# Reworked first-stage weight product (summed outer taps, correction on GPSIMD) and a later place in the turn for the boundary side work

A Trainium2 kernel in Tile, reviewed for correctness before it was run.

## The reference

~~~python
import numpy as np
import jax
import jax.numpy as jnp
def _softmax(x, axis=-1):
    return jax.nn.softmax(x, axis=axis)
def _gelu(x):
    return jax.nn.gelu(x, approximate=True)
def _silu(x):
    return jax.nn.silu(x)
def _sigmoid(x):
    return jax.nn.sigmoid(x)
def _layernorm(x, axis=-1, eps=1e-05):
    m = jnp.mean(x, axis=axis, keepdims=True)
    v = jnp.var(x, axis=axis, keepdims=True)
    return (x - m) / jnp.sqrt(v + eps)
def _scatter_add(tgt, idx, src, axis=0):
    return tgt.at[idx].add(src)
def _segment_sum(src, seg, n):
    return jax.ops.segment_sum(src, seg, n)
kernel_name = 'mk_cond_resid_d1_seqx_r4_586c96'
def setup_inputs(seed: int=0):
    np.random.seed(seed)
    _w = jnp.asarray
    def _rec_inputs():
        import jax
        import jax.numpy as jnp
        _rk = jax.random.key(seed)
        x = -0.0003929 + 0.9999 * jax.random.normal(jax.random.fold_in(_rk, 1), (128, 64, 1024), jnp.float32)
        _lenS = 64 - jax.random.randint(jax.random.fold_in(_rk, 7), (128,), 0, max(1, 64 // 4) + 1, jnp.int32)
        _lenS2 = 64 - jax.random.randint(jax.random.fold_in(_rk, 8), (128,), 0, max(1, 64 // 4) + 1, jnp.int32)
        cond_512 = 0.00782532 + 1.00527 * jax.random.normal(jax.random.fold_in(_rk, 11), (128, 128), jnp.float32)
        return (x, cond_512)
    x, cond_512 = _rec_inputs()
    def _L0_cond_setup():
        import jax, jax.numpy as jnp
        from jax import lax
        import numpy as np
        CIN, COUT, K, STYLE_DIM = (64, 64, 3, 128)
        N_LAYERS = 4
        TYPES = ('same', 'upsample', 'same', 'downsample')
        SCALE = 1.0 / float(np.sqrt(CIN * K ** 2))
        EPS = 1e-08
        _BK = np.array([1.0, 3.0, 3.0, 1.0], dtype=np.float32)
        BLUR_K = _BK / _BK.sum()
        def _blur(x, kern, pad):
            B, C, _ = x.shape
            xp = jnp.pad(x, ((0, 0), (0, 0), (pad[0], pad[1])))
            w = jnp.broadcast_to(kern.astype(x.dtype)[None, None, :], (C, 1, kern.shape[0]))
            return lax.conv_general_dilated(xp, w, (1,), 'VALID', feature_group_count=C, dimension_numbers=('NCH', 'OIH', 'NCH'))
        def _conv_same(x, w):
            p = (K - 1) // 2
            return lax.conv_general_dilated(x[None], w, (1,), [(p, p)], dimension_numbers=('NCH', 'OIH', 'NCH'))[0]
        def _conv_down(x, w):
            return lax.conv_general_dilated(x[None], w, (2,), 'VALID', dimension_numbers=('NCH', 'OIH', 'NCH'))[0]
        def _conv_up(x, w_t):
            return lax.conv_transpose(x[None], w_t, (2,), 'VALID', dimension_numbers=('NCH', 'IOH', 'NCH'), transpose_kernel=True)[0]
        def _layer(x, style, w, b, mw, mb, typ):
            s = style @ mw.T + mb
            weight = SCALE * w * s[:, None, :, None]
            demod = lax.rsqrt(jnp.sum(weight * weight, axis=(2, 3)) + EPS)
            weight = weight * demod[:, :, None, None]
            blur_k = jnp.asarray(BLUR_K)
            if typ == 'same':
                out = jax.vmap(_conv_same)(x, weight) + b[None, :, None]
            elif typ == 'upsample':
                out = jax.vmap(_conv_up)(x, weight.transpose(0, 2, 1, 3)) + b[None, :, None]
                out = _blur(out, 2.0 * blur_k, (1, 1))
            elif typ == 'downsample':
                xb = _blur(x, blur_k, (2, 2))
                out = jax.vmap(_conv_down)(xb, weight) + b[None, :, None]
            else:
                raise NotImplementedError(typ)
            return out
        key = jax.random.key(seed)
        ks = jax.random.split(key, 6)
        B, L = (16, 1024)
        return {'x': jax.random.normal(ks[0], (B, CIN, L), dtype=jnp.float32), 'style': jax.random.normal(ks[1], (B, STYLE_DIM), dtype=jnp.float32), 'weights': jax.random.normal(ks[2], (N_LAYERS, COUT, CIN, K), dtype=jnp.float32), 'biases': jax.random.normal(ks[3], (N_LAYERS, COUT), dtype=jnp.float32) * 0.1, 'mod_w': jax.random.normal(ks[4], (N_LAYERS, CIN, STYLE_DIM), dtype=jnp.float32) / np.sqrt(STYLE_DIM), 'mod_b': 1.0 + 0.1 * jax.random.normal(ks[5], (N_LAYERS, CIN), dtype=jnp.float32)}
    _L0_cond_all = _L0_cond_setup()
    _L0_cond_in = {k: v for k, v in _L0_cond_all.items() if k in ('weights', 'biases', 'mod_w', 'mod_b')}
    del _L0_cond_all
    return {'x': x, 'cond_512': cond_512, 'L0_cond_weights': _L0_cond_in['weights'], 'L0_cond_biases': _L0_cond_in['biases'], 'L0_cond_mod_w': _L0_cond_in['mod_w'], 'L0_cond_mod_b': _L0_cond_in['mod_b']}
def reference(x, cond_512, L0_cond_weights, L0_cond_biases, L0_cond_mod_w, L0_cond_mod_b):
    import jax
    import jax.numpy as jnp
    def _L0_cond_ref(x, style, weights, biases, mod_w, mod_b):
        import jax, jax.numpy as jnp
        from jax import lax
        import numpy as np
        CIN, COUT, K, STYLE_DIM = (64, 64, 3, 128)
        N_LAYERS = 4
        TYPES = ('same', 'upsample', 'same', 'downsample')
        SCALE = 1.0 / float(np.sqrt(CIN * K ** 2))
        EPS = 1e-08
        _BK = np.array([1.0, 3.0, 3.0, 1.0], dtype=np.float32)
        BLUR_K = _BK / _BK.sum()
        def _blur(x, kern, pad):
            B, C, _ = x.shape
            xp = jnp.pad(x, ((0, 0), (0, 0), (pad[0], pad[1])))
            w = jnp.broadcast_to(kern.astype(x.dtype)[None, None, :], (C, 1, kern.shape[0]))
            return lax.conv_general_dilated(xp, w, (1,), 'VALID', feature_group_count=C, dimension_numbers=('NCH', 'OIH', 'NCH'))
        def _conv_same(x, w):
            p = (K - 1) // 2
            return lax.conv_general_dilated(x[None], w, (1,), [(p, p)], dimension_numbers=('NCH', 'OIH', 'NCH'))[0]
        def _conv_down(x, w):
            return lax.conv_general_dilated(x[None], w, (2,), 'VALID', dimension_numbers=('NCH', 'OIH', 'NCH'))[0]
        def _conv_up(x, w_t):
            return lax.conv_transpose(x[None], w_t, (2,), 'VALID', dimension_numbers=('NCH', 'IOH', 'NCH'), transpose_kernel=True)[0]
        def _layer(x, style, w, b, mw, mb, typ):
            s = style @ mw.T + mb
            weight = SCALE * w * s[:, None, :, None]
            demod = lax.rsqrt(jnp.sum(weight * weight, axis=(2, 3)) + EPS)
            weight = weight * demod[:, :, None, None]
            blur_k = jnp.asarray(BLUR_K)
            if typ == 'same':
                out = jax.vmap(_conv_same)(x, weight) + b[None, :, None]
            elif typ == 'upsample':
                out = jax.vmap(_conv_up)(x, weight.transpose(0, 2, 1, 3)) + b[None, :, None]
                out = _blur(out, 2.0 * blur_k, (1, 1))
            elif typ == 'downsample':
                xb = _blur(x, blur_k, (2, 2))
                out = jax.vmap(_conv_down)(xb, weight) + b[None, :, None]
            else:
                raise NotImplementedError(typ)
            return out
        out = x
        for i, typ in enumerate(TYPES):
            out = _layer(out, style, weights[i], biases[i], mod_w[i], mod_b[i], typ)
        return out
    x = x + _L0_cond_ref(x, cond_512, L0_cond_weights, L0_cond_biases, L0_cond_mod_w, L0_cond_mod_b)
    return x
_drawn_inputs = setup_inputs
def setup_inputs(seed=0):
    import zlib
    import numpy as np
    out = dict(_drawn_inputs(seed))
    spreads = {}
    factors = {}
    for name, (base, spread) in spreads.items():
        noise = np.random.default_rng([zlib.crc32(name.encode()), seed]).standard_normal(out[name].shape)
        drawn = base * np.exp(spread * noise) if base else spread * noise
        out[name] = jnp.asarray(drawn.astype(out[name].dtype))
    for name, factor in factors.items():
        out[name] = (out[name] * factor).astype(out[name].dtype)
    return out
~~~

## The kernel before

This version passed the check below.

Parts that the change does not touch are left out, as marked.

~~~python
from contextlib import ExitStack
import concourse.bass as bass
import concourse.tile as tile
from concourse import mybir
from concourse._compat import with_exitstack
F32 = mybir.dt.float32
AF = mybir.ActivationFunctionType
ALU = mybir.AluOpType
PSUM = bass.MemoryType.PSUM
NL = 4
C = 64
K = 3
EPS = 1e-8
SCALE = 1.0 / float((C * K**2) ** 0.5)
BLUR2 = [x / 32.0 for x in (1.0, 6.0, 15.0, 20.0, 15.0, 6.0, 1.0)]
@with_exitstack
def kernel_body(
    ctx: ExitStack,
    tc: tile.TileContext,
    x: bass.AP,
    x_ends: bass.AP,
    params_s: bass.AP,
# ... lines 23 to 25 left out
):
    nc = tc.nc
    NP, P, NXC = x.shape
    B = 2 * NP
    NQ = B // 4
    HB = B // 2
    NT = 9
    T, Bo = slice(0, C), slice(C, P)
    HALF = (T, Bo)
    nc_v, nc_a, nc_g = nc.vector, nc.scalar, nc.gpsimd
    ctx.enter_context(tc.manual_schedule())
    const = ctx.enter_context(tc.tile_pool(name="const", bufs=1))
    setup = ctx.enter_context(tc.tile_pool(name="setup", bufs=2))
    wd_pool = ctx.enter_context(tc.tile_pool(name="wd_pool", bufs=4))
    s_pool = ctx.enter_context(tc.tile_pool(name="s_pool", bufs=4))
    r_pool = ctx.enter_context(tc.tile_pool(name="r_pool", bufs=2))
    wf_pool = ctx.enter_context(tc.tile_pool(name="wf_pool", bufs=3))
    tpool = ctx.enter_context(tc.tile_pool(name="tpool", bufs=2))
    mpool = ctx.enter_context(tc.tile_pool(name="mpool", bufs=1))
    gpool = ctx.enter_context(tc.tile_pool(name="gpool", bufs=1))
    opool = ctx.enter_context(tc.tile_pool(name="opool", bufs=2))
    ps_conv = ctx.enter_context(tc.tile_pool(name="ps_conv", bufs=2, space=PSUM))
    ps_w = ctx.enter_context(tc.tile_pool(name="ps_w", bufs=1, space=PSUM))
    ps_y = ctx.enter_context(tc.tile_pool(name="ps_y", bufs=1, space=PSUM))
    NM = 2 * C
    N1 = 16
    PS = NM + N1 + 2 * NL
    par_s = const.tile([P, PS + NM + B - N1], F32, name="par_s")
    KC = K * C
    par = const.tile([P, 8 * KC + C], F32, name="par")
# ... lines 56 to 75 left out
    wio = {2: weights(0), 3: weights(cuts[1]), 0: weights(cuts[2]), 1: weights(cuts[2] + KC)}
    woi = {2: weights(cuts[1] + KC), 0: weights(cuts[2] + 2 * KC), 1: weights(cuts[2] + 3 * KC)}
    NX = 2
    PL = NXC // 3
    Xs = [const.tile([P, 2, NXC], F32, name=f"X{i}") for i in range(NX)]
# ... lines 81 to 85 left out
    one = const.tile([P, 1], F32, name="one")
    eps = const.tile([P, 1], F32, name="eps")
    Z = const.tile([P, 384], F32, name="Z")
    E = const.tile([P, NT, C], F32, name="E")
    w1s = const.tile([P, K + 1, K, C], F32, name="w1s")
# ... lines 91 to 96 left out
    Xe = const.tile([P, B, 8], F32, name="Xe")
    def unit(pool, name):
        if pool is ps_w:
            return [pool.tile([P, 512], F32, tag=f"u{r}", name=f"{name}_{r}") for r in range(2)]
        t = pool.tile([P, 2, 512], F32, tag="u", name=name)
        return [t[:, r, :] for r in range(2)]
    NB = 340
    Y = ps_y.tile([P, 2, 512], F32, name="Y")
    def zeros_to_y(sets, n, start=True):
        for i in range(sets):
            rows = HALF[i % 2]
            for cols in HALF:
                nc.tensor.matmul(
# ... lines 110 to 112 left out
                    start=start,
                    stop=True,
                    skip_group_check=not start,
                )
    sc, ssq, var, dm, nw = (
        const.tile([P, NL, B], F32, name=n) for n in ("sc", "ssq", "var", "dm", "nw")
    )
    wsq = const.tile([P, NL, K, C], F32, name="wsq")
    q2 = const.tile([P, NL, C], F32, name="q2")
    mbs = const.tile([P, NL], F32, name="mbs")
# ... lines 123 to 125 left out
    def mod_matmul(bs, ps, ls=range(NL)):
        for l in ls:
            for cols in HALF:
                nc.tensor.matmul(
                    by_layer(ps, bs)[cols, l], mwT(l), styT(bs), start=True, stop=True
                )
    def mod_scale(bs, src, ls):
# ... lines 133 to 143 left out
    def q2_sum(ls):
        nc_v.tensor_add(q2[T, ls], wsq[T, ls, 0, :], wsq[T, ls, 1, :])
        nc_v.tensor_add(q2[T, ls], q2[T, ls], wsq[T, ls, 2, :])
    def var_matmul(bs, ps, ls=range(NL), start=True):
        for l in ls:
            first = start if isinstance(start, bool) else l == start[0]
            for cols in HALF:
                nc.tensor.matmul(
# ... lines 152 to 154 left out
                    start=first,
                    stop=True,
                    skip_group_check=not first,
                )
    def var_root(bs, src, ls=slice(0, NL), dst=None, eng=nc_a):
        src = by_layer(src, bs)[:, ls]
        dst = dm[:, ls, bs] if dst is None else dst
        nc_a.activation(dst, src, AF.Abs_reciprocal_sqrt, bias=eps)
        if eng is nc_a:
            nc_a.activation(var[:, ls, bs], src, AF.Identity, bias=eps)
        else:
            eng.tensor_scalar(var[:, ls, bs], src, EPS, None, op0=ALU.add)
    d2 = const.tile([P, 16], F32, name="d2")
    n2 = const.tile([P, 16], F32, name="n2")
# ... lines 169 to 177 left out
    ALT, ODD, DOWN = slice(0, 4, 2), slice(1, 4, 2), (slice(3, 4), slice(1, 2))
    tA, tB, tC, t0, t0b, t0c, t3, td, tb = (
        const.tile([P, NQ, 2], F32, name=n) for n in ("tA", "tB", "tC", "t0", "t0b", "t0c", "t3", "td", "tb")
    )
    def table(eng, t, bs, upper, lower, src, mul):
        qs = slice(bs.start // 4, bs.stop // 4)
        for rows, sel in ((T, upper), (Bo, lower)):
            sel = sel if isinstance(sel, tuple) else (sel,)
            n = 2 // len(sel)
            for i, s in enumerate(sel):
                v = src.rearrange("c (q s) -> c q s", s=4)[rows, :, s]
                dst = t[rows, qs, n * i : n * (i + 1)]
                if isinstance(mul, float):
                    eng.tensor_scalar_mul(dst, v, mul)
                else:
                    m = mul.rearrange("c (q s) -> c q s", s=4)[rows, :, s]
                    eng.tensor_mul(dst, v, m)
    def table_A(bs, d):
        table(nc_v, tA, bs, slice(0, 4, 3), slice(1, 3), sc[:, 3, bs], d)
# ... lines 197 to 200 left out
    def table_0_kinds():
        for t, f in ((t0b, 1.0 / 3.0), (t0c, -2.0)):
            nc_g.tensor_scalar_mul(t, t0, f)
    def table_C(bs, eng=nc_g):
        table(eng, tC, bs, slice(0, 2), slice(2, 4), dm[:, 1, bs], dm[:, 0, bs])
    def table_3(bs):
        table(nc_g, t3, bs, ALT, ODD, dm[:, 3, bs], var[:, 3, bs])
        table(nc_g, td, bs, slice(0, 2), slice(2, 4), dm[:, 3, bs], 1.0)
    def table_b(bs):
        table(nc_g, tb, bs, slice(0, 2), slice(2, 4), oc[:, bs], 1.0)
    def blur_scale(ks):
        for i in ks:
            nc_a.activation(w1s[:, i], w1r, AF.Copy, scale=BLUR2[i])
    def blur_matmul(ps, ks):
        n = len(BLUR2)
        plan = [[], []]
        for b in range(n):
            for r, (lo, hi) in enumerate(((0, 5), (5, NT))):
                i, j = max(lo, b), min(hi, b + K)
                if i < j:
                    plan[r].append((b, i, j, lo))
        plan[1].reverse()
        for k in ks:
            for r, rows in enumerate(HALF):
                if k >= len(plan[r]):
                    continue
                b, i, j, lo = plan[r][k]
                for cols in HALF:
                    nc.tensor.matmul(
                        ps[r][cols, C * (i - lo) : C * (j - lo)],
                        idn[rows],
                        w1s[rows, min(b, n - 1 - b), i - b : j - b],
                        start=False,
                        stop=(k == len(plan[r]) - 1),
                        skip_group_check=True,
                    )
    def blur_copy(ps, engs):
        for r, (i, j) in enumerate(((0, 5), (5, NT))):
            dst, src = E[:, i:j].rearrange("c e i -> c (e i)"), ps[r][:, : (j - i) * C]
            if engs[r] is nc_a:
                nc_a.copy(dst, src)
            else:
                engs[r].tensor_copy(dst, src)
    w3 = wio[3]
    Wq = {}
    chain = {}
    def scaled_copy(eng, dst, src, f):
        if eng is nc_a:
            nc_a.activation(dst, src, AF.Copy, scale=f)
        else:
            eng.tensor_scalar(dst, src, f, None, op0=ALU.mult)
    w3x = const.tile([P, 5, C], F32, name="w3x")
    w2n = const.tile([P, 2, C], F32, name="w2n")
    En = const.tile([P, 4, C], F32, name="En")
    def split_weights():
        nc_g.tensor_copy(w3x[:, :K], w3)
        nc_g.tensor_add(w3x[:, K:], w3[:, : K - 1], w3[:, 1:])
        nc_g.tensor_add(w2n, woi[2][:, : K - 1], woi[2][:, 1:])
        nc_g.tensor_scalar_mul(w2n, w2n, -1.0)
    def negated_taps():
        nc_g.tensor_scalar_mul(En, E[:, 1:8:2], -1.0)
    DIRECT = 3
    def scale3(q, engs=(nc_a, nc_a)):
        wd = []
        src = w3 if q < DIRECT else w3x
        n = src.shape[1]
        for j in range(2):
            t = wd_pool.tile([P, 5, C], F32, tag="wd", name=f"wd{q}_{j}")
            scaled_copy(engs[j], t[:, :n], src, tA[:, q, j : j + 1])
            wd.append(t)
        chain[q] = wd
    def tap_matmul(ps, wd, at, n, weight, taps, first=False, last=False):
        for r, rows in enumerate(HALF):
            for c, cols in enumerate(HALF):
                nc.tensor.matmul(
                    ps[r][cols, at * C : (at + n) * C],
                    weight[rows],
                    wd[c if r == 0 else 1 - c][rows, taps],
                    start=first,
                    stop=last,
                    skip_group_check=True,
                )
    def s_tiles(q):
        t = s_pool.tile([P, 2, 8, C], F32, tag="S", name=f"S{q}")
        return [t[:, r] for r in range(2)], t
    def flat(t):
        return t.rearrange("c a o -> c (a o)")
    EVEN = slice(0, K, 2)
    plain = set()
    def stage1(q, pool=None, engs=(nc_a, nc_a), between=None):
        wd = chain[q]
        ps = unit(pool or ps_w, f"psS{q}")
        plain.add(q)
        for k in range(K):
            tap_matmul(ps, wd, k, K, woi[2][:, k, :], slice(0, K), first=k == 0, last=k == K - 1)
        if between:
            between()
        st, _ = s_tiles(q)
        for r in range(2):
            scaled_copy(engs[r], flat(st[r][:, 2:7]), ps[r][:, : 5 * C], tB[:, q, r : r + 1])
        chain[q] = st
        return ps
    def stage1_a(q, ps=None):
        ps = ps or unit(ps_w, f"psS{q}")
        wd = chain[q]
        tap_matmul(ps, wd, 3, 2, woi[2][:, 0, :], EVEN, first=True)
        tap_matmul(ps, wd, 4, 2, woi[2][:, 2, :], EVEN)
        tap_matmul(ps, wd, 2, 1, woi[2][:, 1, :], slice(1, 2))
        st, t = s_tiles(q)
        for r in range(2):
            src = ps[r][:, 2 * C : 6 * C].rearrange("c (a o) -> c a o", o=C)
            scaled_copy(nc_a, st[r][:, 0:7:2], src, tB[:, q, r : r + 1])
        chain[q] = wd, ps, st, t
    def stage1_b(q, eng=nc_v):
        wd, ps, st, t = chain[q]
        tap_matmul(ps, wd, 3, 1, w2n[:, 0, :], slice(3, 4))
        tap_matmul(ps, wd, 5, 1, w2n[:, 1, :], slice(4, 5), last=True)
        for r in range(2):
            at = slice(3, 6, 1 if eng is nc_v else 2)
            sums = blocks(ps, at)[r]
            n = sums.shape[1]
            p1 = st[r][:, 0:1, :].to_broadcast([P, n, C])
            nc_v.scalar_tensor_tensor(
                st[r][:, at, :], sums, tB[:, q, r : r + 1], p1, op0=ALU.mult, op1=ALU.add
            )
        if eng is not nc_v:
            eng.tensor_add(t[:, :, 4], t[:, :, 4], t[:, :, 0])
        chain[q] = st
        whole[q] = t
    SHARED = 5, 6
    pshare = const.tile([P, 2, 2, C], F32, name="pshare")
    whole, shared_ps = {}, {}
    later = wsq.rearrange("c l k o -> c (l k) o")
    Ed, Wd = later[:, :6], later[:, 6:8]
    def tap_differences():
        d = Ed[:, :4].rearrange("c (a b) o -> c a b o", a=2)
        for b in range(2):
            nc_g.tensor_sub(d[:, :, b], E[:, 4 * b : 4 * b + 5 : 4], E[:, 2:7:4])
        nc_g.tensor_sub(Ed[:, 4:], En[:, 1:4:2], En[:, 2:3].to_broadcast([P, 2, C]))
    def share_sums(q):
        t = whole[q]
        nc_v.tensor_add(t[:, :, 1:8:6], t[:, :, 2:4], t[:, :, 4:6])
    def chain_matmul(dst, weight, st, slots, last=False):
        for r, rows in enumerate(HALF):
            for c, cols in enumerate(HALF):
                nc.tensor.matmul(
                    dst[r][cols],
                    weight[rows],
                    st[c if r == 0 else 1 - c][rows, slots, :],
                    start=False,
                    stop=last,
                    skip_group_check=True,
                )
    def share(q, ps):
        p12, p34 = (blocks(ps, slice(i, i + 1)) for i in SHARED)
        chain_matmul(p12, E[:, 2], chain[q], slice(1, 2))
        chain_matmul(p34, E[:, 6], chain[q], slice(1, 2))
        chain_matmul(p34, En[:, 2], chain[q], slice(7, 8))
    def share_out(q, ps):
        for r, src in enumerate(blocks(ps, slice(SHARED[0], SHARED[1] + 1))):
            nc_a.copy(pshare[:, r], src)
    def share_copy(q):
        ps = unit(ps_w, f"psR{q}")
        for r in range(2):
            nc_a.copy(
                ps[r][:, 2 * C : 6 * C].rearrange("c (a b o) -> c a b o", a=2, b=2),
                pshare[:, r, :, None, :].to_broadcast([P, 2, 2, C]),
            )
        shared_ps[q] = ps
    def stage2_rest(q):
        ps = shared_ps.pop(q)
        block = lambda i, n=1: [b[:, (i + 1) * C : (i + 1 + n) * C] for b in ps]
        apart = [b[:, C : 5 * C].rearrange("c (a b o) -> c a b o", a=2, b=2)[:, :, 0] for b in ps]
        plan = (
# ... lines 375 to 392 left out
    def stage2(q, pool=None, engs=(nc_a, nc_a), between=None):
        st = chain[q]
        shared = q in shared_ps
        ps = stage2_rest(q) if shared else unit(pool or ps_w, f"psR{q}")
        for n, e in enumerate(() if shared else (-2, -1, 0, 1, 2, 3, 4, 5, 6)):
            if e % 2 == 0:
# ... lines 399 to 402 left out
            for r, rows in enumerate(HALF):
                for c, cols in enumerate(HALF):
                    src = st[c if r == 0 else 1 - c]
                    nc.tensor.matmul(
# ... lines 407 to 410 left out
                        stop=(n == 8),
                        skip_group_check=True,
                    )
        if between:
            between()
        t = r_pool.tile([P, 2, 10, C], F32, tag="R", name=f"R{q}")
# ... lines 417 to 420 left out
    TAPS = slice(0, 9, 3), slice(1, 9, 3), slice(2, 9, 3)
    def tap(kind, g):
        return K * g + kind
    def new_w(q):
        Wq[q] = (
            wf_pool.tile([P, 9, 2, C], F32, tag="Wf", name=f"Wf{q}"),
            wf_pool.tile([P, 3, K, 2, C], F32, tag="H", name=f"H{q}"),
        )
    def tap_shares():
        nc_g.tensor_sub(Wd[:, 0], woi[0][:, 0, :], woi[0][:, 1, :])
        nc_g.tensor_sub(Wd[:, 1], woi[0][:, 2, :], woi[0][:, 1, :])
    def blocks(ps, at):
        return [b.rearrange("c (a o) -> c a o", o=C)[:, at, :] for b in ps]
    def same_row(dst, weight, t, slots, first=False, last=False):
        for r, rows in enumerate(HALF):
            for c, cols in enumerate(HALF):
                nc.tensor.matmul(
# ... lines 438 to 441 left out
                    stop=last,
                    skip_group_check=True,
                )
    def w_by_group(q, r):
        return Wq[q][0][:, :, r].rearrange("c (g k) o -> c g k o", k=K)
    def stage3_out(q, ps, kinds, engs=(nc_a, nc_a)):
        for r in range(2):
# ... lines 449 to 451 left out
            scaled_copy(engs[r], dst, src, t0[:, q, r : r + 1])
    def r_sums(q, eng):
        t = chain[q]
        for r in (slice(0, 2),) if eng is nc_v else PAIR:
            eng.tensor_add(t[:, r, 7:10], t[:, r, 0:6:2], t[:, r, 1:7:2])
    shared_w = {}
    def stage3_b(q, ps, ahead):
        new_w(q)
        t = chain[q]
        plan = (
            (slice(3, 4), w0s[1][:, 2, :], slice(5, 6)),
            (slice(3, 4), w0s[1][:, 1, :], slice(6, 7)),
            (slice(4, 5), w0s[2][:, 2, :], slice(6, 7)),
            (slice(0, 3), woi[0][:, 1, :], slice(7, 10)),
        )
        for i, (at, weight, slots) in enumerate(plan):
            if ahead and i == len(plan) - 1:
                share(ahead, ps)
            same_row(blocks(ps, at), weight, t, slots, i == 0, i == len(plan) - 1)
        pw = shared_w[q] = unit(ps_w, f"psW{q}")
        same_row(blocks(pw, slice(0, 1)), woi[0][:, 0, :], t, slice(0, 1))
        for r in range(2):
            src = ps[r][:, : K * C].rearrange("c (a o) -> c a o", o=C)
# ... lines 475 to 480 left out
    def stage3_a(q):
        t, pw = chain[q], shared_w.pop(q)
        plan = (
            (slice(1, 6, 2), Wd[:, 0], slice(1, 6, 2)),
            (slice(2, 7, 2), Wd[:, 1], slice(0, 5, 2)),
            (slice(2, 7, 2), woi[0][:, 0, :], slice(2, 7, 2)),
            (slice(3, 6, 2), woi[0][:, 2, :], slice(1, 4, 2)),
        )
        for i, (at, weight, slots) in enumerate(plan):
# ... lines 490 to 494 left out
    def stage3(q, part, pool=None, engs=(nc_a, nc_a)):
        t = chain[q]
        ps = unit(pool or ps_w, f"psW{q}_{part}")
        if part == 0:
            new_w(q)
# ... lines 500 to 522 left out
    def residual(q, made):
        W = Wq[q][0]
# ... lines 525 to 533 left out
    def taps(q):
        W, H_ = Wq[q]
# ... lines 536 to 548 left out
    NJ = NB + 2
    Ts = {}
    Gs = {}
    A = {}
    SLOT = {0: ("T04", 0), 4: ("T04", 1), 1: ("T12", 0), 2: ("T12", 1), 3: ("T3", 0)}
    BOTH_PAIRS = slice(0, 2)
    PAIR = slice(0, 1), slice(1, 2)
# ... lines 556 to 558 left out
    def t_tile(q, tag):
        if (q, tag) not in Ts:
            Ts[q, tag] = tpool.tile([P, 2, 1 + (tag != "T3"), PL], F32, tag=tag, name=f"{tag}_{q}")
        return Ts[q, tag]
    def g_tile(q):
        if q not in Gs:
            Gs[q] = gpool.tile([P, 2, 3 * PL], F32, tag="G", name=f"G{q}")
# ... lines 566 to 574 left out
    def in_g2(q, pairs=BOTH_PAIRS):
        if q < NQ:
            X, g = g_tile(q)
            sum_of(plane(g, 2, pairs), plane(X, 3, pairs), 0.5, plane(X, 2, pairs), ALU.subtract)
    def in1(q, eng):
        if q < NQ:
            t, g = t_tile(q, "T12"), Gs[q]
            eng.tensor_add(t[:, :, 0, :NJ], plane(g, 2), plane(g, 1))
    def in2(q, eng):
        if q < NQ:
            t, g = t_tile(q, "T12"), Gs[q]
            eng.tensor_sub(t[:, :, 1, :NJ], plane(g, 2), plane(g, 1))
    def in04(q, pairs=BOTH_PAIRS):
        if q < NQ:
# ... lines 589 to 594 left out
    def product(q, m, ps, groups=range(K)):
        W, H_ = Wq[q]
        tag, i = SLOT[m]
        for g in groups:
            for s, rows in enumerate(HALF):
                for c, cols in enumerate(HALF):
# ... lines 601 to 604 left out
                    nc.tensor.matmul(
                        ps[s][cols, :NB],
                        w,
                        Ts[q, tag][rows, c, i, g : g + NB],
                        start=(g == 0 and m == 3),
                        stop=(g == K - 1),
                        skip_group_check=True,
                    )
    def m_tile(tag, q, bufs=1):
        return mpool.tile([P, 2, NB], F32, tag=tag, name=f"{tag}_{q}", bufs=bufs)
# ... lines 615 to 622 left out
    def open_a(q):
        A[q] = ps_conv.tile([P, 2, 512], F32, tag="u", name=f"psA{q}")
        return banks(q)
    def conv3(q, pool=None):
        if pool:
            A[q] = unit(pool, f"psA{q}")
        elif q not in A:
            open_a(q)
        product(q, 3, banks(q))
# ... lines 632 to 635 left out
    def conv1(q, *groups):
        product(q, 1, banks(q), groups or range(K))
    def sum1(q):
        y1w[q] = m_tile("y1", q, 2)
        for s, a in parts(q):
            sum_of(y1w[q][:, s], a, 2.0, m3c[q][:, s])
    def conv2(q, *groups):
        product(q, 2, banks(q), groups or range(K))
    def sum2(q, steps=(0, 1), wide=True):
        if 0 in steps:
            m3 = m3c.pop(q)
# ... lines 647 to 651 left out
    def conv4(q, *groups):
        product(q, 4, Y_banks, groups or range(K))
    def conv0(q, *groups):
        product(q, 0, banks(q), groups)
    os = {}
    def output(q, i, s, eng=nc_a):
        if q not in os:
            os[q] = opool.tile([P, 2, K, NB], F32, tag="o", name=f"o{q}")
        d3, add = td[:, q, s : s + 1], tb[:, q, s : s + 1]
        src = (banks(q)[s][:, :NB], y1w[q][:, s], Y[:, s, :NB])[i]
        dst = os[q][:, s, i]
        if eng is nc_a:
            nc_a.activation(dst, src, AF.Identity, bias=add, scale=d3)
        else:
            eng.tensor_scalar(dst, src, d3, add, op0=ALU.mult, op1=ALU.add)
    def store(q, s, planes=slice(0, K), queue=nc.sync):
        queue.dma_start(
# ... lines 669 to 671 left out
    raw = const.tile([P, 512], F32, name="raw")
    WIDE = 6
# ... lines 674 to 680 left out
    a1, b1s, c0f, c2f, Da, oc = (
        const.tile([P, B], F32, name=n) for n in ("a1", "b1s", "c0f", "c2f", "Da", "oc")
    )
    wsum = const.tile([P, 3, C], F32, name="wsum")
    cc = [const.tile([P, B], F32, name=f"cc{l}") for l in range(2)]
    def weight_sums(*layers):
        for i in layers:
            w = (woi[1], wio[2], wio[3])[i]
            nc_g.tensor_add(wsum[:, i, :], w[:, 0, :], w[:, 1, :])
            nc_g.tensor_add(wsum[:, i, :], wsum[:, i, :], w[:, 2, :])
    w0s = [woi[0]] + [const.tile([P, K, C], F32, name=f"w0s{i}") for i in range(2)]
    idn3 = const.tile([P, C], F32, name="idn3")
    x3 = const.tile([P, 2, C], F32, name="x3")
    def scaled_weights():
        for t, f in zip(w0s[1:], (1.0 / 3.0, -2.0)):
            nc_g.tensor_scalar_mul(t, woi[0], f)
        nc_g.tensor_scalar_mul(idn3, idn, 1.0 / 3.0)
    def vector_a1(bs):
# ... lines 699 to 710 left out
    def const_matmul(l, bs, ps):
        src = c0f if l == 0 else cc[l - 1]
        for cols in HALF:
            nc.tensor.matmul(
                ps[cols, : bs.stop - bs.start], wsum[T, l, :], src[T, bs], start=True, stop=True
            )
    def const_of(l, bs):
# ... lines 718 to 722 left out
    def const_first(l, bs):
        src = c0f if l == 0 else cc[l - 1]
        for cols in HALF:
            nc.tensor.matmul(
# ... lines 727 to 729 left out
                start=False,
                stop=True,
                skip_group_check=True,
            )
    def const_rest(l, bs, src):
# ... lines 735 to 744 left out
    Xm = const.tile([P, B, 8], F32, name="Xm")
    Xs0 = [Xm[:, :HB], Xm[:, HB:]]
    a0, c0, a2, c2 = (const.tile([P, HB], F32, name=n) for n in ("a0", "c0", "a2", "c2"))
    g1 = const.tile([P, 6, C], F32, name="g1")
    Ye = [const.tile([P, HB, 8], F32, name=f"Ye{s}") for s in range(2)]
    Ue = [const.tile([P, HB, 11], F32, name=f"Ue{s}") for s in range(2)]
    Ve = [const.tile([P, HB, 12], F32, name=f"Ve{s}") for s in range(2)]
    Oe = const.tile([P, B, 3], F32, name="Oe")
# ... lines 753 to 776 left out
    def setup1(part):
        blurred(g1, woi[1], 0.25, 0.75, part)
    def setup3():
        for rows, bs in ((T, slice(0, HB)), (Bo, slice(HB, B))):
            nc_v.tensor_copy(a2[rows], Da[rows, bs])
            nc_v.tensor_copy(c2[rows], c2f[rows, bs])
    def ends_matmul(ps, n, taps, weight, moving, wide=WIDE):
        for i in reversed(range(taps)):
# ... lines 785 to 787 left out
            for r, rows in enumerate(HALF):
                for c, cols in enumerate(HALF):
                    dst = ps[r][cols, : HB * w].rearrange("c (b j) -> c b j", j=w)
                    nc.tensor.matmul(
# ... lines 792 to 795 left out
                        stop=(i == 0),
                        skip_group_check=True,
                    )
    def ends0(ps):
# ... lines 800 to 882 left out
    PART = slice(0, 16), slice(16, 32), slice(32, B)
    pm = [unit(ps_conv, f"psM{i}") for i in range(2)]
    BOTH = nc_a, nc_v
    LATER = slice(PART[0].stop, B)
# ... lines 887 to 923 left out
    stage1(0, None, BOTH, rest_of_var)
    in_g01(0, PAIR[0])
    scale3(1)
    scale3(2)
    def rest_of_scales():
        var_root(first, pm[0][1], eng=nc_v)
        var_newton(first)
        table_C(first, nc_v)
    stage2(0, None, BOTH, rest_of_scales)
    mod_matmul(LATER, pm[1][1], (2, 3))
    nc_a.copy(raw[:, :n_later], pm[1][1][:, :n_later])
    for of in (vector_c0, vector_a1, vector_b1, table_3, vector_Da, vector_c2):
        of(first)
    weight_sums(1, 2)
    stage1(1, ps_conv)
    in_g01(0, PAIR[1])
    in3(0)
    nc_v.memset(Xs[1][:, :, 0:1], 0.0)
    load(1)
    stage3(0, 0, None, BOTH)
    stage3(0, 1, ps_conv, BOTH)
    const_first(0, first)
    stage1(2)
    combine_a(0)
    const_rest(0, first, const_of(0, first))
    in_g2(0)
    load(NX)
    split_weights()
    in1(0, nc_v)
    combine_b(0)
    in2(0, nc_v)
    stage2(1, ps_conv)
    conv3(0)
    copy_m3(0)
    const_first(1, first)
    const_rest(1, first, const_of(1, first))
    in3(1)
    stage3(1, 0)
    mod_by_layer(LATER, raw, sc, AF.Identity)
    conv1(0)
    const_first(2, first)
    sum1(0)
    in04(0)
    const_rest(2, first, const_of(2, first))
    table_b(first)
    for of in (table_B, vector_a1, table_0, vector_b1, vector_c2):
        of(PART[1])
    negated_taps()
    stage3(1, 1)
    mod_by_layer(LATER, raw, ssq, AF.Square)
    scale3(3)
    conv2(0)
    REST = PART[2]
    SLOTS = {
        10: (ends0, 6, rest0),
        14: (ends1(0), 5, lambda: rest1(0)),
        15: (ends1(1), 4, lambda: rest1(1)),
        19: (ends2, 8, rest2),
    }
    def high(n):
        return Y[:, 1, NB + 4 : NB + 4 + n]
    SMALL = {
        1: (0, PART[1]),
        2: (1, PART[1]),
        3: (2, PART[1]),
        4: (0, REST),
        5: (1, REST),
        6: (2, REST),
    }
    def small(q):
        l, bs = SMALL[q]
        dst = high(bs.stop - bs.start)
        src = c0f if l == 0 else cc[l - 1]
        for cols in HALF:
            nc.tensor.matmul(
                dst[cols], wsum[T, l, :], src[T, bs], start=False, stop=True, skip_group_check=True
            )
    def small_rest(q):
        l, bs = SMALL[q]
        const_rest(l, bs, high(bs.stop - bs.start))
    def layers(i, j):
        return REST, slice(i, j)
    EXTRA = {
        (1, 1): lambda: (small_rest(1), tap_shares()),
        (2, 1): lambda: (small_rest(2), var_root(REST, Y[:, 0])),
        (2, 2): lambda: (table_B(REST), vector_a1(REST)),
        (3, 0): lambda: (var_newton(*layers(2, 3)), var_newton(*layers(0, 2))),
        (3, 1): lambda: (table_A(REST, dm[:, 2, REST]), small_rest(3)),
        (3, 2): lambda: (
            table_b(PART[1]),
            (table_0(REST), table_0_kinds()),
            vector_b1(REST),
            vector_c0(REST),
        ),
    }
    TABLES = {
        4: lambda: (table_C(REST), vector_c2(REST), vector_Da(REST), tap_differences()),
        5: lambda: table_3(REST),
        6: zeros,
    }
    SIDE = {
        4: lambda: var_newton(*layers(3, 4)),
        5: lambda: small_rest(4),
        6: lambda: small_rest(5),
        7: lambda: (small_rest(6), table_b(REST)),
        8: lambda: setup_x(0),
        9: lambda: setup_x(1),
        10: setup0,
        11: lambda: add0(0),
        12: lambda: add0(1),
        13: lambda: setup1(0),
        15: setup3,
        16: lambda: rest1_bias(0),
        17: lambda: rest1_bias(1),
        18: lambda: (rest1_edges(0), rest1_edges(1)),
        20: lambda: add2(0),
        21: lambda: add2(1),
        22: lambda: blur_side(0, 0),
        23: lambda: blur_side(1, 0),
        24: lambda: blur_side(0, 1),
        25: lambda: blur_side(1, 1),
        26: lambda: blur_side(0, 2),
        27: lambda: blur_side(1, 2),
    }
    LATE = {13: lambda: setup1(1)}
    def extra(*at):
        EXTRA.get(at, lambda: None)()
    def side(work, q):
        work.get(q, lambda: None)()
    AHEAD = 3
    FIRST = AHEAD + 1
    def sharing(q):
        return FIRST < q < NQ - 4
    def late(q):
        return AHEAD <= q < NQ - 2
    def outputs(q, i):
        for r in range(2):
            output(q, i, r)
            if late(q):
                store(q, r, slice(i, i + 1))
    def early_turn(q):
        n, c, s = q + 1, q + 2, q + 3 + (q >= AHEAD)
        twice = q == AHEAD
        if q == 1:
            nc.sync.dma_start(Xe, x_ends)
        stage2(c)
        sum2(q, wide=False)
        if q == 0:
            in_g01(n)
        if q == 1:
            in_g2(n)
            load(n + NX)
        combine_a(n)
        combine_b(n)
        if q == 0:
            in_g2(n)
            load(n + NX)
        conv4(q)
        if q == 0:
            var_matmul(PART[1], var_of(PART[1]), start=False)
            var_root(PART[1], var_of(PART[1]))
            var_newton(PART[1])
            table_A(PART[1], dm[:, 2, PART[1]])
            for of in (table_C, vector_c0, table_3, vector_Da):
                of(PART[1])
        if q < 2:
            in1(n, nc_v)
            in2(n, nc_v)
        for i in range(2):
            output(q, 2, i)
        if late(q):
            for i in range(2):
                store(q, i, slice(2, K))
        stage3(c, 0)
        conv3(n)
        copy_m3(n)
        extra(q, 0)
        if q in SMALL:
            l, bs = SMALL[q]
# ... lines 1103 to 1121 left out
        if q > 1:
            in_g2(c)
            if not late(q):
                load(c + NX)
        extra(q, 1)
# ... lines 1127 to 1153 left out
            scale3(s + 2)
        conv2(n, 1, 2)
        for i in range(2):
            store(q, i, slice(0, 1 if late(q) else K))
    def turn_of(q):
        n, c, s = q + 1, q + 2, q + 4
        entry = q == FIRST
        stage2(c)
        if not entry:
            identity(n)
            if s < NQ:
                scale3(s)
        if entry:
            sum2(q, wide=False)
            conv4(q)
            combine_a(n)
            r_sums(c, nc_v)
        else:
            conv2(q)
            r_sums(c, nc_g)
            sum2(q)
            in2(n, nc_g)
        side(TABLES, q)
        for i in range(3):
            load(c + 1, slice(i, i + 1))
        stage3_b(c, open_a(n), c + 1 if sharing(q) else 0)
        if entry:
            conv0(q, 0, 1)
        else:
            combine_a(n, True)
            conv4(q)
        stage3_a(c)
        combine_b(n)
        conv3(n)
        copy_m3(n)
        if entry:
            outputs(q, 2)
        else:
            conv0(q, 0)
        if s < NQ:
            stage1_a(s)
        if not entry:
            outputs(q, 2)
        in04(n)
        in_g2(c)
        if not entry:
            in_g01(c)
        side(SIDE, q)
        if q in SMALL:
            l, bs = SMALL[q]
            nc_v.memset(high(bs.stop - bs.start), 0.0)
        conv0(q, *((2,) if entry else (1, 2)))
        if entry:
            conv1(n, 0, 1)
            outputs(q, 1)
        if s < NQ:
            stage1_b(s)
        if sharing(q + 1):
            share_sums(s)
        if entry:
            in_g01(c)
        if sharing(q):
            share_copy(c + 1)
        if not entry:
            outputs(q, 1)
        outputs(q, 0)
        if q in SLOTS:
            matmuls, width, rest = SLOTS[q]
            conv1(n, 0, 1)
            slot(matmuls, width, Y_banks)
            rest()
        if s == NQ:
            slot(ends3, 3, unit(ps_w, "psE"), 3)
            rest3()
        if q in SMALL:
            small(q)
        conv1(n, *((2,) if entry or q in SLOTS else range(K)))
        sum1(n)
        in3(c)
        side(LATE, q)
        if s == NQ:
            in04(c)
        in1(c, nc_g)
    for q in range(FIRST):
        early_turn(q)
    for q in range(FIRST, NQ - 3):
        turn_of(q)
    q, n, c = NQ - 3, NQ - 2, NQ - 1
    stage2(c)
    conv2(q)
    in2(n, nc_g)
    stage3(c, 0)
    sum2(q, (0,), False)
    combine_a(n)
    sum2(q, (1,))
    conv4(q)
    combine_b(n)
    conv3(n)
    outputs(q, 2)
    copy_m3(n)
    in_g01(c)
    in_g2(c)
    in3(c)
    stage3(c, 1)
    conv0(q, 0)
    conv1(n)
    outputs(q, 1)
    sum1(n)
    combine_a(c)
    combine_b(c, (0,))
    conv0(q, 1, 2)
    outputs(q, 0)
    conv2(n)
    sum2(n, (0,), False)
    combine_b(c, (1,))
    in1(c, nc_v)
    sum2(n, (1,))
    combine_b(c, (2,))
    in2(c, nc_v)
    q, n = NQ - 2, NQ - 1
    conv3(n)
    copy_m3(n)
    conv4(q, 0, 1)
    for i in range(2):
        output(q, 1, i)
    conv1(n)
    sum1(n)
# ... lines 1281 to 1299 left out
    conv4(q)
    for i, (eng, queue) in enumerate(zip(BOTH, (nc.sync, nc_a))):
        output(q, 2, i, eng)
        store(q, i, slice(2, K), queue)
    conv0(q, *range(K))
    for i, (eng, queue) in enumerate(zip(BOTH, (nc_a, nc.sync))):
        output(q, 0, i, eng)
        store(q, i, slice(0, 1), queue)
def kernel(x, cond_512, L0_cond_weights, L0_cond_biases, L0_cond_mod_w, L0_cond_mod_b):
# ... lines 1309 to 1315 left out
    B, _, L = x.shape
# ... lines 1317 to 1320 left out
    NBL = 170
    PL = 2 * NBL + 4
# ... lines 1323 to 1364 left out
    for name, a in ins.items():
        a = np.ascontiguousarray(a)
        arrays[f"in_{name}"] = a
        args.append(
            nc.dram_tensor(f"in_{name}", a.shape, mybir.dt.from_np(a.dtype), kind="ExternalInput").ap()
        )
    for i, shape in enumerate(([B // 4, 2 * C, 2, 6 * NBL], [2 * C, B * 3])):
        args.append(nc.dram_tensor(f"out_{i}", shape, F32, kind="ExternalOutput").ap())
# ... lines 1373 to 1381 left out
~~~

## The change

The product of the last two layers' three-tap weights already gets its odd positions from products of summed taps; this version treats the middle position the same way. One matmul of (w0+w2) with (d0+d2) replaces the two cross products, and the outer products are subtracted afterwards on GPSIMD, so TensorE streams fewer columns. A sixth block in `w3x` and a new tile `w2o` hold the summed taps. From turn 8 the boundary side work of turns without a slot of matmuls moves to the end of the turn, off the path of the main work.

~~~diff
--- before.py
+++ after.py
@@ -248,25 +248,29 @@
         if eng is nc_a:
             nc_a.activation(dst, src, AF.Copy, scale=f)
         else:
             eng.tensor_scalar(dst, src, f, None, op0=ALU.mult)
-    w3x = const.tile([P, 5, C], F32, name="w3x")
+    w3x = const.tile([P, 6, C], F32, name="w3x")
     w2n = const.tile([P, 2, C], F32, name="w2n")
     En = const.tile([P, 4, C], F32, name="En")
     def split_weights():
         nc_g.tensor_copy(w3x[:, :K], w3)
-        nc_g.tensor_add(w3x[:, K:], w3[:, : K - 1], w3[:, 1:])
+        nc_g.tensor_add(w3x[:, K : K + 2], w3[:, : K - 1], w3[:, 1:])
         nc_g.tensor_add(w2n, woi[2][:, : K - 1], woi[2][:, 1:])
         nc_g.tensor_scalar_mul(w2n, w2n, -1.0)
+    w2o = const.tile([P, C], F32, name="w2o")
+    def outer_taps():
+        nc_g.tensor_add(w3x[:, K + 2], w3[:, 0], w3[:, 2])
+        nc_g.tensor_add(w2o, woi[2][:, 0], woi[2][:, 2])
     def negated_taps():
         nc_g.tensor_scalar_mul(En, E[:, 1:8:2], -1.0)
     DIRECT = 3
     def scale3(q, engs=(nc_a, nc_a)):
         wd = []
         src = w3 if q < DIRECT else w3x
         n = src.shape[1]
         for j in range(2):
-            t = wd_pool.tile([P, 5, C], F32, tag="wd", name=f"wd{q}_{j}")
+            t = wd_pool.tile([P, 6, C], F32, tag="wd", name=f"wd{q}_{j}")
             scaled_copy(engs[j], t[:, :n], src, tA[:, q, j : j + 1])
             wd.append(t)
         chain[q] = wd
     def tap_matmul(ps, wd, at, n, weight, taps, first=False, last=False):
@@ -302,11 +306,12 @@
         return ps
     def stage1_a(q, ps=None):
         ps = ps or unit(ps_w, f"psS{q}")
         wd = chain[q]
-        tap_matmul(ps, wd, 3, 2, woi[2][:, 0, :], EVEN, first=True)
-        tap_matmul(ps, wd, 4, 2, woi[2][:, 2, :], EVEN)
-        tap_matmul(ps, wd, 2, 1, woi[2][:, 1, :], slice(1, 2))
+        for n, k in enumerate((1, 0, 2)):
+            at = (3, 2, 5)[k]
+            tap_matmul(ps, wd, at, 1, woi[2][:, k, :], slice(k, k + 1), first=n == 0)
+        tap_matmul(ps, wd, 4, 1, w2o, slice(5, 6))
         st, t = s_tiles(q)
         for r in range(2):
             src = ps[r][:, 2 * C : 6 * C].rearrange("c (a o) -> c a o", o=C)
             scaled_copy(nc_a, st[r][:, 0:7:2], src, tB[:, q, r : r + 1])
@@ -323,9 +328,13 @@
             nc_v.scalar_tensor_tensor(
                 st[r][:, at, :], sums, tB[:, q, r : r + 1], p1, op0=ALU.mult, op1=ALU.add
             )
         if eng is not nc_v:
-            eng.tensor_add(t[:, :, 4], t[:, :, 4], t[:, :, 0])
+            eng.tensor_sub(t[:, :, 1:8:6], t[:, :, 0:5:4], t[:, :, 2:7:4])
+            eng.tensor_add(t[:, :, 4], t[:, :, 1], t[:, :, 7])
+        else:
+            nc_g.tensor_add(t[:, :, 1], t[:, :, 2], t[:, :, 6])
+            nc_g.tensor_sub(t[:, :, 4], t[:, :, 4], t[:, :, 1])
         chain[q] = st
         whole[q] = t
     SHARED = 5, 6
     pshare = const.tile([P, 2, 2, C], F32, name="pshare")
@@ -967,8 +976,9 @@
     const_rest(2, first, const_of(2, first))
     table_b(first)
     for of in (table_B, vector_a1, table_0, vector_b1, vector_c2):
         of(PART[1])
+    outer_taps()
     negated_taps()
     stage3(1, 1)
     mod_by_layer(LATER, raw, ssq, AF.Square)
     scale3(3)
@@ -1051,8 +1061,9 @@
     def side(work, q):
         work.get(q, lambda: None)()
     AHEAD = 3
     FIRST = AHEAD + 1
+    SPREAD = 8
     def sharing(q):
         return FIRST < q < NQ - 4
     def late(q):
         return AHEAD <= q < NQ - 2
@@ -1197,9 +1208,10 @@
         in04(n)
         in_g2(c)
         if not entry:
             in_g01(c)
-        side(SIDE, q)
+        if q < SPREAD or q in SLOTS:
+            side(SIDE, q)
         if q in SMALL:
             l, bs = SMALL[q]
             nc_v.memset(high(bs.stop - bs.start), 0.0)
         conv0(q, *((2,) if entry else (1, 2)))
@@ -1229,8 +1241,10 @@
             small(q)
         conv1(n, *((2,) if entry or q in SLOTS else range(K)))
         sum1(n)
         in3(c)
+        if q >= SPREAD and q not in SLOTS:
+            side(SIDE, q)
         side(LATE, q)
         if s == NQ:
             in04(c)
         in1(c, nc_g)
~~~

## The check

The check is the build for the chip, then a run in the instruction-level simulator with its race detector on. The run must end, and the outputs must be finite and agree with the reference within bounds. The ways it can end:

A. it passes
B. a data race: two accesses to the same memory (SBUF, PSUM or DRAM) that nothing orders, a PSUM bank conflict among them
C. a semaphore race: a wait that different increments can meet, or an increment or clear that is not ordered with a wait and can change what the wait sees
D. deadlock or hang: instructions wait on each other for ever, whether the build finds the cycle, the simulator stops, or the run times out
E. NaN or inf turns up in an output or on the way
F. wrong values: finite, but they differ from the reference by more than the check allows
G. a read of memory that was never written or still holds another tile's data, or an access out of bounds
H. the build refuses the kernel: no space, an operand or instruction that the hardware rules do not allow, or a check of the builder such as low-precision accumulation
I. the chip stops the program with an error

## The review, before the run

**Algebra.** Write M=w1d1, P0=w0d0, P4=w2d2 and O=(w0+w2)(d0+d2). The loop over `(1, 0, 2)` with `at = (3, 2, 5)[k]` puts M in block 2, P0 in block 3 and P4 in block 5. The `w2o` matmul puts O in block 4. The copy to `st[r][:, 0:7:2]` gives slot 0=M, 2=P0, 4=O, 6=P4, all times `tB`. The wanted middle value is O−P0−P4+M.
- Vector path: the `scalar_tensor_tensor` over blocks 3 to 5 leaves O+M in slot 4. GPSIMD forms slot 1=P0+P4 and subtracts it. Correct.
- Other path: `t[:, :, 1:8:6]` takes slots 1 and 7, giving M−P0 and O−P4. Their sum goes to slot 4. Correct.
- Odd slots: `w2n` still meets `wd` blocks 3 and 4, because the sums are written to `K : K + 2`. Blocks 3 and 5 hold P0 and P4 as before.

**PSUM bits.** This is the subtle place. `share_copy` writes columns 2C:6C from ScalarE, and `stage2_rest` appears to accumulate on them, so TensorE must have left those bits set.
- The old order wrote blocks 3–4, 4–5 and 2. The new one writes 2, 3, 5 and 4, which is the same set.
- `first=n == 0` issues one start matmul for each bank and column half, before any other write there. No later start clears a finished block.
- The bits left behind are therefore identical. By the Trainium skill's PSUM page, a start clears bits over the bank and the written quadrants only, and leaves data alone.

**Scratch slots 1 and 7.** `share` reads them only after `share_sums`, which rewrites both after `stage1_b` in program order. The old code left them unwritten for unshared groups, so no visible or previously legal reader depends on them. `share_sums` now waits on GPSIMD for slot 4. Tile tracks this dependency and the overwrite of slot 1.

**Initialisation order.** `outer_taps()` comes before `scale3(3)`, the first call that takes `w3x`; groups 0 to 2 use `w3`. `n = src.shape[1]` is now 6 and the `wd` tile holds 6. `w2o` is written before any group of 3 or above can reach `stage1_a`.

**Moved side work.** Turns 10 and 15, which have both side work and a slot, keep the old place.
- `setup_x` (8, 9) still precedes `setup0` (10).
- `setup1(0)` (13) still precedes `LATE` 13 and slot 14.
- `rest1_*` (16–18) precedes slot 19, and `blur_side` (22–27) precedes `ends3` in turn 28.
- Turns 4 to 7, with the `small_rest` reads of Y, are below `SPREAD` and unmoved.
- At the old place in turns 8 and above, `conv4` had already reused Y, so these routines are unlikely to read slot results from it.

**Deadlock.** Every new wait points back in program order. GPSIMD waits for ScalarE and VectorE results already issued, and VectorE waits for that GPSIMD work. `ps_w` allocation order is unchanged in the visible code.

**Operand rules.** GPSIMD touches only SBUF tiles here. `[P,2,2,C]` with slots 1 and 7 was already the output shape in `share_sums`, on VectorE.

**Numerics.** The subtraction is fp32 with terms of similar size, like the existing scheme. Rounding grows slightly.

**Space: least trusted.** The change adds 256 B (`w3x`), 256 B (`w2o`) and 4×256 B (`wd`), 1536 B per partition.
- Visible tiles before it come to about 206,400 B. One 2,720 B tile for `m3c` makes about 209,100 B.
- The Trainium skill's SBUF page gives about 208 KiB, or 212,992 B, as usable. That leaves at most about 3.9 KB before hidden allocations.
- Another `mpool` tag of 2,720 B would break the build. `Ed` and `Wd` reusing `wsq` suggests space was already watched. The visible code shows no such further tag, so the addition fits as far as can be counted.

Chances: A 74%, B 2%, C 1%, D 3%, E 1%, F 6%, G 2%, H 10%, I 1%.

Forecast: A

## The result

The version passed the check.

## An earlier try

An earlier version of this change read memory that it had not written, or went out of bounds:

~~~text
RuntimeError: Attempt to read data for sbuf tensor a0_162 (id: 55) accessed memory that's uninitialized
~~~

From that version to this one:

~~~diff
--- before.py
+++ after.py
@@ -1203,19 +1203,19 @@
             conv0(q, 0)
         if s < NQ:
             stage1_a(s)
         if not entry:
             outputs(q, 2)
         in04(n)
         in_g2(c)
         if not entry:
             in_g01(c)
-        if q < SPREAD:
+        if q < SPREAD or q in SLOTS:
             side(SIDE, q)
         if q in SMALL:
             l, bs = SMALL[q]
             nc_v.memset(high(bs.stop - bs.start), 0.0)
         conv0(q, *((2,) if entry else (1, 2)))
         if entry:
             conv1(n, 0, 1)
             outputs(q, 1)
         if s < NQ:
@@ -1236,19 +1236,19 @@
             rest()
         if s == NQ:
             slot(ends3, 3, unit(ps_w, "psE"), 3)
             rest3()
         if q in SMALL:
             small(q)
         conv1(n, *((2,) if entry or q in SLOTS else range(K)))
         sum1(n)
         in3(c)
-        if q >= SPREAD:
+        if q >= SPREAD and q not in SLOTS:
             side(SIDE, q)
         side(LATE, q)
         if s == NQ:
             in04(c)
         in1(c, nc_g)
     for q in range(FIRST):
         early_turn(q)
     for q in range(FIRST, NQ - 3):
         turn_of(q)
~~~

## Which parts matter

Each of these was run through the same check:

- the change without its part at lines 252 to 252 (from `w3x = const.tile([P, 5, C], F32, name="w3x")`) of the kernel before: was refused by the build ("IndexError: index 5 for dimension 1 is out of range [0, 5) for [128, 5, 64]. Note bass does not support negative indexing. /   line 1388, in kernel: kernel_body(tc, *args) /   line 980, in kernel_body: outer_taps()")
- the change without its part at lines 306 to 308 (from `tap_matmul(ps, wd, 3, 2, woi[2][:, 0, :], EVEN, first=True)`) of the kernel before: gave wrong values ("output 0 (128, 64, 1024): relative error 2.417e-01 (under 2e-2 is asked for); farthest at (101, 57, 623): -2.260568618774414 for 0.7919766306877136")

## Why

**Side work against slot.** The earlier try decides this place. It moved the side work of every turn from `SPREAD` (8) on to the end of the turn, and the simulator stopped on an uninitialised read of `a0_162`. The two versions differ only in the two conditions that mention `SLOTS`.

`SIDE` and `SLOTS` share two keys, 10 and 15. Turn 15 runs `setup3`, whose printed body writes `a2` and `c2`. That leaves turn 10, where `SIDE` has `setup0` and `SLOTS` has `(ends0, 6, rest0)`.

In code order, `slot(matmuls, width, Y_banks)` and `rest()` come before the late place of `side(SIDE, q)`. A reader of `a0` in that slot was therefore issued before any write of `a0`, and a read with no earlier write has nothing to wait for. In the passing version, `if q < SPREAD or q in SLOTS:` issues `setup0` before the slot of its own turn.

The bodies of `setup0`, `ends0` and `rest0` are left out. That `setup0` writes `a0`, and which of the other two reads it, is inferred. Whether turn 15 also needed the exception was not run.

**The other moved turns.** `turn_of` runs q from 4 to 28, because NQ is 32. `setup_x` ends in turn 9, `setup1` in turn 13, `rest1_edges` in turn 18 and `blur_side` in turn 27. Each stays ahead of the slot that follows it (10, 14, 19, and `ends3` in turn 28), even at the end of its turn. `LATE[13]` still follows `SIDE[13]`.

**The two halves of the algebra.** The new `stage1_a` puts O=(w0+w2)(d0+d2) into block 4, with P0=w0d0 in block 3 and P4=w2d2 in block 5. On its vector path the new `stage1_b` takes the excess away with `nc_g.tensor_sub(t[:, :, 4], t[:, :, 4], t[:, :, 1])`, where slot 1 holds P0+P4.

With the old first matmul lines kept, block 4 already holds w0d2+w2d0, and the subtraction removes terms that were never there. That run gave a relative error of 2.417e-01 against 2e-2.

**PSUM.** In `first=n == 0` only the first `tap_matmul` call of the loop has a true value, and it writes block 2 of each bank and column half. The later ones write blocks 3, 5 and 4 with no start, so each finds clear bits and overwrites. `stage1_b` then accumulates onto blocks 3 and 5. A start on a later matmul of the group, after block 3 or 5 is written, would clear the bits there, and the next accumulation onto that block would overwrite P0 or P4; that slip was not run.

**Slots 1 and 7.** Slot 1 is now scratch in both paths of `stage1_b`, and slot 7 in the path without VectorE as `eng`; `share_sums` writes both again for shared groups. The vector path reads slot 1 on GPSIMD before VectorE overwrites it. `share_sums(s)` comes after `stage1_b(s)` in code order, so the tracked dependency holds it back. The race detector found nothing.

**Sixth block.** `outer_taps()` writes `w3x[:, K + 2]`. With `w3x` still five wide, the build stopped with "index 5 for dimension 1 is out of range [0, 5)". The call stands before `scale3(3)`, the first group that uses `w3x`; a later place was not run. The accepted build also settles that the extra 1,536 bytes per partition fit.

**Not settled.** No run isolates the GPSIMD corrections, the width of `wd`, or the value of `SPREAD`. No run shows whether the change is faster.

## On a chip

The simulator pass leaves the time gained and the rounding on silicon open; nothing shown measures either. The new pairs of GPSIMD instructions through slots 1, 4 and 7 do not meet the hazard that the Trainium skill page "GPSIMD Engine Reference" describes for consecutive Pool instructions, which is reading partitions that a different core wrote in the Pool instruction before. The code keeps the same partitions throughout.

## The review in hindsight

The forecast was right. The algebra was worked out block by block for both paths of `stage1_b`, and the run with the old `stage1_a` lines confirms that the two halves depend on each other. The line "Turns 10 and 15, which have both side work and a slot, keep the old place" names exactly the condition that separates this version from the one that failed.

The gap is one of explanation. SBUF space was called the least trusted place and H got 10%; the space fitted. With the `SLOTS` condition in place the 2% for G was right, but the placement of side work got a few lines. The review recorded that turns 10 and 15 stay put but did not say what would break otherwise. `slot` and `rest()` stand before the late place, so `setup0` would have come after the slot of its own turn. The printed order of `turn_of` shows that.

The remark that the moved routines are "unlikely to read slot results" from Y was a likelihood, since most of their bodies are left out.

## What to carry to other kernels

When setup work moves later inside a turn or loop body, list the trips in which that work and its consumer share the trip, and compare their new order: here one shared trip was enough to read a tile before its first write. A check on the order between trips does not cover this. When a product is rebuilt from summed operands with a later correction, check the matmuls and the correction as one unit: here the old matmuls with the new correction gave finite, wrong values (the reverse was not run).
